# A change to a kernel

A Trainium2 kernel in raw Bass. Each change is traced through the code before it is run; then its result is given, and at the end why.

## The inputs

From the reference program:

~~~python
kernel_name = 'mk_xattn_ffn_d2_seqx_r8_87b434'
~~~

The reference program's inputs, by name, type and shape:

~~~text
x: float32 [32, 64, 512]
ctx_4096: float32 [32, 64, 512]
L0_xattn_Wq: float32 [512, 4096]
L0_xattn_bq: float32 [4096]
L0_xattn_Wkv: float32 [512, 2048]
L0_xattn_bkv: float32 [2048]
L0_xattn_Wo: float32 [4096, 512]
L0_xattn_bo: float32 [512]
L0_ffn_gate_w: float32 [512, 8]
L0_ffn_up_w: float32 [512, 1024]
L0_ffn_down_w: float32 [1024, 512]
L0_ffn_fc1_w: float32 [512, 256]
L0_ffn_fc2_w: float32 [256, 512]
L0_ffn_expert_w: float32 [256, 256]
L0_ffn_ln_gamma: float32 [512]
L0_ffn_ln_beta: float32 [512]
L1_xattn_wq: float32 [512, 512]
L1_xattn_wk: float32 [128, 512]
L1_xattn_wv: float32 [128, 512]
L1_xattn_wo: float32 [512, 512]
L1_xattn_ln_w: float32 [512]
L1_ffn_W_gate: float32 [512, 8]
L1_ffn_b_gate: float32 [8]
L1_ffn_W_e: float32 [8, 512, 512]
L1_ffn_b_e: float32 [8, 512]
~~~

## The kernel

This version passes the check below. Parts that the changes do not touch are left out, as marked.

~~~python
from contextlib import ExitStack
import concourse.bass as bass
from concourse import mybir
F32 = mybir.dt.float32
F16 = mybir.dt.float16
U32 = mybir.dt.uint32
ACT = mybir.ActivationFunctionType
ALU = mybir.AluOpType
AX = mybir.AxisListType
ds = bass.ds
P = 128
D = 512
KC = D // P
NTOK = 32 * 64
NT = NTOK // P
NC = 4
CH = NTOK // NC
TC = CH // P
BC = CH // 64
NG = 8
# ... lines 21 to 36 left out
def w(eng, sem, value):
    if not (isinstance(value, int) and value <= 0):
        eng.wait_ge(sem, value)
def build(nc, x, ctxT, wB, biasB, bo, up, down, small0, fc2, gam, bet, wq1, wkv1, wo1, lnw, we, be, bg, out):
    with ExitStack() as stack:
# ... lines 42 to 50 left out
        R2 = sb("R2", 21504)
# ... lines 52 to 55 left out
        yn = sb("yn", D, F32)
# ... lines 57 to 79 left out
        GW = 10240
# ... lines 81 to 119 left out
        x_in = [sem(f"x_in{c}") for c in range(NC)]
        const_in, gb_in, be_in, out_done = sem("const_in"), sem("gb_in"), sem("be_in"), sem("out_done")
        w_scaled, w_hi, w_lo = sem("w_scaled"), sem("w_hi"), sem("w_lo")
# ... lines 123 to 125 left out
        n_bn, n_mv, n_arg, n_ln, n_r0, n_a, n_a2, n_b, n_r = (sem("n_" + s) for s in "bn mv arg ln r0 a a2 b r".split())
        n_xn, n_hi, n_lo, n_turned, n_stored = (sem("n_" + s) for s in "xn hi lo turned stored".split())
# ... lines 128 to 133 left out
        u_mm, u_rel, u_sq, u_hi, u_lo = (sem("u_" + s) for s in "mm rel sq hi lo".split())
        g_mm, g_top, g_sum = sem("g_mm"), sem("g_top"), sem("g_sum")
        f_mm, f_rt, f_y, f_t, f_g, f_b, f_add = (sem("f_" + s) for s in "mm rt y t g b add".split())
# ... lines 137 to 141 left out
        b_t, b_tev, b_o, b_on, b_ohi, b_olo = (sem("b_" + s) for s in "t tev o on ohi olo".split())
        a_to, a_toev, a_y, a_add = (sem("a_" + s) for s in "to toev y add".split())
        r_mm, r_lg, r_top, r_idx, r_f, r_m1, r_m2, r_mask = (sem("r_" + s) for s in "mm lg top idx f m1 m2 mask".split())
# ... lines 145 to 154 left out
        def _(sp):
# ... lines 156 to 188 left out
            sp.wait_ge(bo_added, NT)
# ... lines 190 to 202 left out
            sp.wait_ge(w_lo, 48)
# ... lines 204 to 207 left out
            sp.wait_ge(out_done, 16 * NT)
        @block.gpsimd
        def _(pool):
# ... lines 211 to 217 left out
            def split(conv, src, hi, lo, scale=WS, row_scale=None):
# ... lines 219 to 226 left out
                g.tensor_scalar(hi, src, 1.0, 1.0, ALU.mult, ALU.mult).then_inc(w_hi, 1)
                pool.wait_ge(w_hi, conv + 1)
                g.tensor_tensor(lo, src, hi, ALU.subtract).then_inc(w_lo, 1)
# ... lines 230 to 236 left out
            def group_piece(k, slot, arrivals, par, j):
                alone(pool, raw_in[slot], arrivals * 16)
                off, n = ((0, 2048), (4096, 1024), (6144, 2048))[j]
                hi, lo = halves(R2, GW * par + off, n)
                split(k, raw[:, slot, 0:n], hi, lo)
            def add_bo(c):
                for t in range(c * TC, (c + 1) * TC):
                    pool.wait_ge(n_xn, t + 1)
                    g.tensor_tensor(X[:, t, :], X[:, t, :], bob, ALU.add).then_inc(bo_added, 1)
# ... lines 246 to 249 left out
            for h in range(2):
# ... lines 251 to 255 left out
                last.then_inc(w0_half if h == 0 else w_lo, 1)
# ... lines 257 to 264 left out
            pool.wait_ge(w_lo, 2)
# ... lines 266 to 282 left out
            with pool.Fori(0, 3) as i:
                for par in range(2):
                    pool.wait_ge(y_mm, i * 32 + 16 * (par + 1))
                    for j in range(3):
                        k = 3 * par + j
                        group_piece(i * 6 + 10 + k, k % 2, i * 3 + 5 + k // 2 + 1, par, j)
# ... lines 289 to 310 left out
            pool.wait_ge(n_lo, NT + TC)
            split(39, raw[:, 0, :], *halves(AW, 6144, 2048))
            for m, e in enumerate(EXPERT_ORDER):
                if m == 2:
                    pool.wait_ge(u_mm, 12 * NC)
                if m == 4:
                    pool.wait_ge(g_mm, NC)
                    g.memset(ks[:, :, :, 3, :], 0.0).then_inc(z_ready, 1)
                    g.memset(qs[:, :, 3, :], 0.0).then_inc(z_ready, 1)
                    pool.wait_ge(f_mm, 2 * NT)
                    pool.wait_ge(n_lo, 2 * NT + 1)
                    pool.wait_ge(z_ready, 3)
                    pool.wait_ge(w_lo, 44)
# ... lines 324 to 327 left out
            def add_experts(n):
                for e in range(1, NE):
# ... lines 330 to 332 left out
                    g.tensor_tensor(acc, acc, tmp[:, e % 2, :], ALU.add).then_inc(e_acc, 1)
                pool.wait_ge(e_acc, n * (NE - 1) + NE - 1)
                xt = X[:, ds(n, 1), :].rearrange("p a d -> p (a d)")
                g.tensor_tensor(xt, xt, acc, ALU.add).then_inc(x_done, 1)
            add_experts(0)
            with pool.Fori(1, NT) as n:
                add_experts(n)
        def newton(dve, s, k, n, sem_r0, sem_a, sem_a2, sem_b, sem_r):
# ... lines 341 to 346 left out
            nc.vector.tensor_scalar(a_, b_, -0.5, 1.5, ALU.mult, ALU.add).then_inc(sem_b, 1)
# ... lines 348 to 355 left out
        cbn = cstat[:, 0:24].rearrange("p (t k) -> p t k", t=TC)
        cmv = cstat[:, 24:32].rearrange("p (t k) -> p t k", t=TC)
        croot = cstat[:, 32:56]
        def chunk_stats(dve, c, tile):
            for t in range(TC):
                nc.vector.bn_stats(cbn[:, t, :], tile(t)).then_inc(n_bn, 1)
            chunk_var(dve, c)
        def chunk_var(dve, c):
            for t in range(TC):
                alone(dve, n_bn, c * TC + (t + 1))
                nc.vector.bn_aggr(cmv[:, t, :], cbn[:, t, :]).then_inc(n_mv, 1)
            dve.wait_ge(n_mv, c * TC + TC)
            nc.vector.tensor_scalar(croot[:, 0:TC], cmv[:, :, 1], EPS, None, ALU.add).then_inc(n_arg, 1)
# ... lines 369 to 372 left out
        def chunk_xn(dve, n, t, xt, buf):
            if t >= 2:
                dve.wait_ge(n_lo, n - 1)
            nc.vector.tensor_scalar(buf[:, t % 2, :], xt, cmv[:, t, 0:1], croot[:, 5 * TC + t:5 * TC + t + 1],
                                    ALU.subtract, ALU.mult).then_inc(n_xn, 1)
        def tile_lo(dve, n, par, src, turned=None):
            dve.wait_ge(n_hi, n + 1)
            w(dve, n_turned, n - 1 if turned is None else turned)
            nc.vector.tensor_tensor(xs[:, par, 1, :], src, xs[:, par, 0, :], ALU.subtract).then_inc(n_lo, 1)
        def tile_hi(act, n, par, src, turned=None):
            act.wait_ge(n_xn, n + 1)
            w(act, n_turned, n - 1 if turned is None else turned)
            nc.scalar.activation(xs[:, par, 0, :], src, ACT.Copy).then_inc(n_hi, 1)
        def tile_turn(pe, n, par, bank, stored):
            pe.wait_ge(n_lo, n + 1)
            w(pe, n_stored, stored)
            for sk in range(2 * KC):
                last = pe.transpose(banks16[bank][:, sk * P:(sk + 1) * P],
                                    xs[:, par, sk // KC, (sk % KC) * P:(sk % KC + 1) * P], ident)
            last.then_inc(n_turned, 1)
# ... lines 393 to 396 left out
        def norm_stats(dve, n, par, xt, rms=False):
            s = stat[:, 16 * par:16 * par + 16]
            nc.vector.bn_stats(s[:, 0:6], xt).then_inc(n_bn, 1)
            alone(dve, n_bn, n + 1)
            nc.vector.bn_aggr(s[:, 6:8], s[:, 0:6]).then_inc(n_mv, 1)
            dve.wait_ge(n_mv, n + 1)
            nc.vector.tensor_scalar(s[:, 8:9], s[:, 7:8], 1.0 + EPS if rms else 1.0, EPS * EPS if rms else EPS,
                                    ALU.mult, ALU.add).then_inc(n_arg, 1)
        def norm_root(act, n, par):
            root(act, stat[:, 16 * par + 8:16 * par + 14], 1, n - 24, n_arg, n_ln, n_r0)
        def norm_apply(dve, n, par, xt, buf):
            s = stat[:, 16 * par:16 * par + 16]
            newton(dve, s[:, 8:14], 1, n - 24, n_r0, n_a, n_a2, n_b, n_r)
            nc.vector.tensor_scalar(buf, xt, s[:, 6:7], s[:, 13:14], ALU.subtract, ALU.mult).then_inc(n_xn, 1)
        def attn_stat(n):
            return n * 2 + 30 if not isinstance(n, int) or n > 1 else 32 + n
        def ffn_stat(n):
            return n * 2 + 35 if not isinstance(n, int) or n < NT - 2 else 48 + n
        def attn_turn(n):
            return n * 2 + 31 if not isinstance(n, int) or n > 0 else 32
        def ffn_turn(n):
            return n * 2 + 34 if not isinstance(n, int) or n < NT - 1 else 63
        def n_is_first(n):
            return isinstance(n, int) and n == 0
        def has(n, back):
            return not isinstance(n, int) or 0 <= n - back < NT
        def x_tile(n):
            return X[:, n, :] if isinstance(n, int) else X[:, ds(n, 1), :].rearrange("p a d -> p (a d)")
        @block.tensor
        def _(pe):
            pe.wait_ge(id_ready, 1)
            for t in range(TC):
                tile_turn(pe, t, t % 2, 2 + t % 2, t - 1)
            def group3(dst, pairs, incs, last_needs=None):
                m = len(pairs) * len(PASSES)
                k = 0
                for a, b in pairs:
                    if k == m - len(PASSES) and last_needs is not None:
# ... lines 435 to 438 left out
                if incs is not None:
                    last.then_inc(incs, 1)
                return last
            def b_proj(s, c, par, j):
                n = s * 6 + j
                w(pe, p_lo, n - 1)
                if isinstance(s, int) and s < NC and j == 4:
                    pe.wait_ge(w_lo, 3 if s == 0 else s + 4)
                if j < 5:
                    W_ = WBq[par] if j < 4 else WBkv[par]
# ... lines 449 to 452 left out
                else:
                    for t in range(TC):
                        last = group3(banks[1][:, t * P:(t + 1) * P],
                                      [(lambda p, k=k: CT[:, c, p, k, t * P:(t + 1) * P],
                                        lambda p, k=k: WBkv[par][:, p, k, P:2 * P]) for k in range(KC)], None)
# ... lines 458 to 471 left out
            def b_pv(s, jb):
                pe.wait_ge(t_ev, s * 2 + jb // 2 + 1)
                if jb == 0:
                    pe.wait_ge(p_lo, s * 6 + 6)
                if jb >= 2:
                    pe.wait_ge(o_lo, s * 4 + jb - 1)
                out_v = banks[6 + jb % 2].rearrange("p (h b l) -> p h b l", h=HG, b=2)
                for bb in range(2):
                    b = 2 * jb + bb
                    for p in range(2):
                        last = pe.matmul(out_v[:, :, bb, :], V[:, b, p, :],
                                         PTb[:, b * 256:(b + 1) * 256], start=(p == 0), stop=(p == 1))
                last.then_inc(o_mm, 1)
            def b_out(s, par, t):
                pe.wait_ge(o_lo, s * 4 + t + 1)
                if t >= 2:
                    pe.wait_ge(y_add, s * 4 + t - 1)
                group3(banks[4 + t % 2], [(lambda p, h=h: oT[:, p, h, t * P:(t + 1) * P],
                                           lambda p, h=h: WBo[par][:, p, h, :]) for h in range(HG)], y_mm)
# ... lines 491 to 496 left out
            def ffn_job(c, q):
                kind, m = JOBS[q]
                if q >= 2:
                    bank_read(c, q - 2)
                if isinstance(c, int) and c == 0 and kind != UP:
                    pe.wait_ge(w_lo, 31 if kind == FC1 else 33)
                wt, src, n = {UP: (Wup, T1, KC), FC1: (Wfc1, T1, KC), EX: (Wex, xlT, 2)}[kind]
                if q == 5:
                    for t in range(TC):
                        mm = group3(banks[5][:, t * NE:(t + 1) * NE],
                                    [(lambda p, k=k: T1[:, p, k, t * P:(t + 1) * P],
                                      lambda p, k=k: Wg0[:, p, k, :]) for k in range(KC)], None)
                    mm.then_inc(g_mm, 1)
                    pe.wait_ge(u_lo, c * 12 + 4)
                group3(banks[q % 2], [(lambda p, k=k: wt[:, p, k, m * P:(m + 1) * P], lambda p, k=k: src[:, p, k, :])
                                      for k in range(n)], u_mm)
            def b_step(s, c, par, last, norm=None):
                def turn(t):
                    if norm is not None:
                        tile_turn(pe, norm + t, t % 2, 2 + t % 2, norm + t - 1)
                pe.wait_ge(p_lo, s * 6 + 5)
                b_scores(s, 0)
                b_scores(s, 1)
                if last:
                    for t in range(TC):
                        b_out(s - 1, par, t)
# ... lines 523 to 542 stand in the diff
                    if not last:
                        b_proj(*nxt, j)
                if not last and c == NC - 1:
                    pe.wait_ge(w_lo, group_ready(s))
# ... lines 547 to 551 left out
                b_pv(s, 0)
                b_pv(s, 1)
                proj(4)
                b_pv(s, 2)
                b_pv(s, 3)
                proj(5)
                for t in range(TC):
                    if not (isinstance(s, int) and s == NG * NC - 2):
                        b_out(s, par, t)
# ... lines 561 to 563 left out
                if norm is not None:
                    pe.wait_ge(n_stored, norm + TC)
            def group_ready(s):
                if isinstance(s, int):
                    return conv_of_group((s + 1) // NC, 2) + 1
                i, k = s_parts[0], s_parts[1]
                return i * 6 + (7 + 3 * (1 + (k + 1) // NC))
# ... lines 571 to 573 left out
            for j in range(6):
                if j == 2:
                    pe.wait_ge(w_lo, 1)
# ... lines 577 to 579 left out
                if j in (2, 3):
                    for t in (0, 1) if j == 2 else (2, 3):
                        tile_turn(pe, TC + t, t % 2, 2 + t % 2, TC + t - 1)
            pe.wait_ge(n_stored, 2 * TC)
            for s in range(NC):
                b_step(s, s, 0, False, (s + 2) * TC if s < 2 else None)
            with pe.Fori(0, 3) as i:
                for k in range(8):
                    s_parts[0], s_parts[1] = i, k
# ... lines 589 to 596 stand in the diff
                        pe.wait_ge(f_y, c * TC + t - 1)
                    bd, bf = (6, 7) if t % 2 == 0 else (2, 3)
                    tt = slice(t * P, (t + 1) * P)
                    if t == 0 and isinstance(c, int):
                        pe.wait_ge(w_lo, 36)
                    if t == 0:
                        pe.wait_ge(u_lo, c * 12 + 11)
                    group3(banks[bd], [(lambda p, k=k: hT[:, p, k, tt], lambda p, k=k: Wdn[:, p, k, :])
                                       for k in range(INT // P)], f_mm, (u_lo, c * 12 + 12) if t == 0 else None)
                    group3(banks[bf], [(lambda p, k=k: eoT[:, p, k, tt], lambda p, k=k: Wfc2[:, p, k, :])
                                       for k in range(2)], f_mm)
                    n = c * TC + NT + TC
                    if last and t == 0:
                        tile_turn(pe, 32, 0, 4, 32)
                    elif not last and t < 2:
                        for u in (2 * t, 2 * t + 1):
# ... lines 613 to 619 stand in the diff
            def project(n, ctx_t, tt):
                pe.wait_ge(n_stored, attn_turn(n) + 1)
                group3(banks[0], [(lambda p, k=k: tt[:, p, k, :], lambda p, k=k: Wq1[:, p, k, :]) for k in range(KC)], a_q)
                group3(banks[1][:, 0:256], [(lambda p, k=k: ctx_t(p, k), lambda p, k=k: Wkv1[:, p, k, :])
# ... lines 624 to 631 left out
            def turn_k(n):
                pe.wait_ge(a_kdup, n + 1)
                for g in range(NG):
# ... lines 635 to 660 left out
            def weigh_v(n, b):
                pe.wait_ge(b_tev, n * 2 + b + 1)
                if b == 1:
                    pe.wait_ge(b_on, n * 2 + 1)
                for blk in range(16):
                    g = blk % NG
                    for p in range(2):
                        last = pe.matmul(banks[6][:, blk * 16:(blk + 1) * 16], PT1[:, blk * P:(blk + 1) * P],
                                         V1[:, b, p, g * 16:(g + 1) * 16], start=(p == 0), stop=(p == 1))
                last.then_inc(b_o, 1)
# ... lines 671 to 686 left out
            def expert(n, e, tt):
                if isinstance(n, int) and n == 0:
                    pe.wait_ge(w_lo, 41 + EXPERT_ORDER.index(e))
                if not (isinstance(n, int) and n == 0 and e < 2):
# ... lines 691 to 693 left out
            def attn_step(n, buf, ctx_t):
                one, two, more = has(n, 1), has(n, 2), has(n, -1)
                scores(n, 0)
                if two:
                    expert(n - 2, 6, T2[buf])
                scores(n, 1)
                if two:
                    expert(n - 2, 7, T2[buf])
                if one:
                    tile_turn(pe, ffn_stat(n - 1), 0, 7, ffn_turn(n - 1))
                turn_p(n, 0)
# ... lines 705 to 722 stand in the diff
                if more:
                    turn_q(n + 1)
                if one:
                    expert(n - 1, 3, T2[1 - buf])
                if more:
# ... lines 728 to 730 left out
                if one:
                    expert(n - 1, 4, T2[1 - buf])
                    expert(n - 1, 5, T2[1 - buf])
            def ctx_tile(n):
                return lambda p, k: CT[:, n // TC, p, k, (n % TC) * P:(n % TC + 1) * P]
            pe.wait_ge(w_lo, 40)
# ... lines 737 to 742 left out
            pe.wait_ge(w_lo, 48)
# ... lines 744 to 748 left out
            for n in range(NT - 2, NT):
                attn_step(n, n % 2, ctx_tile(n + 1) if n < NT - 1 else None)
            n = NT - 1
            for e in (6, 7):
                expert(n - 1, e, T2[1 - n % 2])
            tile_turn(pe, ffn_stat(n), 0, 7, ffn_turn(n))
# ... lines 755 to 758 left out
        def _(act):
# ... lines 760 to 764 left out
            for t in range(TC):
                tile_hi(act, t, t % 2, xnB[:, t % 2, :])
# ... lines 767 to 771 left out
            def bias_col(g, a):
                return biases[:, ds(g + a, 1)] if not isinstance(g, int) else biases[:, g + a:g + a + 1]
            def proj_hi(s, g, j):
# ... lines 775 to 777 left out
                elif j == 4:
                    sc.activation(kT[:, 0, :], banks[0], ACT.Identity, bias=bias_col(g, 32)).then_inc(p_hi, 1)
                else:
                    v = banks[1].rearrange("p (t d) -> p t d", t=TC)
                    for odd in range(2):
                        for half in range(2):
                            last = sc.activation(V[64 * half:64 * half + 64, odd:BC:2, 0, :],
                                                 v[64 * odd:64 * odd + 64], ACT.Copy, scale=UN)
                    last.then_inc(p_hi, 1)
            def o_part(s, g, jb):
                alone(act, o_mm, s * 4 + jb + 1)
                sc.activation(oT[:, 0, :, jb * P:(jb + 1) * P], banks[6 + jb % 2].rearrange("p (h n) -> p h n", h=HG), ACT.Identity,
                              bias=bias_col(g, 40)).then_inc(o_hi, 1)
            def b_step(s, g, gn, last, norm=None):
# ... lines 792 to 794 left out
                def hi(t):
                    if norm is not None:
                        tile_hi(act, norm + t, t % 2, xnB[:, t % 2, :])
                def turned_x(t):
                    if norm is not None and norm < NT:
                        x_turned(norm + t, t)
                    elif norm is not None:
                        tile_store(act, norm + t, 2 + t % 2, T1[:, :, :, t * P:(t + 1) * P].rearrange("p s k n -> p (s k) n"))
# ... lines 803 to 812 left out
                if last:
                    chunk_root(act, norm // TC)
                    exp(0)
                    exp(1)
                    phi(0)
# ... lines 818 to 830 stand in the diff
                proj(0)
                phi(0)
                phi(1)
                proj(1)
# ... lines 835 to 837 left out
                if norm is not None:
                    chunk_root(act, norm // TC)
                proj(3)
                o_part(s, g, 0)
                o_part(s, g, 1)
                hi(0)
                proj(4)
                hi(1)
                o_part(s, g, 2)
                o_part(s, g, 3)
                proj(5)
                turned_x(0)
                hi(2)
                turned_x(1)
                hi(3)
                turned_x(2)
                turned_x(3)
# ... lines 855 to 857 left out
            tile_hi(act, 4, 0, xnB[:, 0, :])
            tile_hi(act, 5, 1, xnB[:, 1, :])
# ... lines 860 to 862 left out
            tile_hi(act, 6, 0, xnB[:, 0, :])
            x_turned(5, 1)
            tile_hi(act, 7, 1, xnB[:, 1, :])
# ... lines 866 to 870 left out
            for s in range(NC):
                b_step(s, 0, (s + 1) // NC, False, (s + 2) * TC if s < 2 else None)
            with act.Fori(0, 3) as i:
                for k in range(8):
                    b_step(i * 8 + (NC + k), i * 2 + (1 + k // NC), i * 2 + (1 + (k + 1) // NC), False)
            for s in range(28, 32):
                b_step(s, s // NC, (s + 1) // NC, s == 31, NT if s == 31 else None)
            act.wait_ge(y_mm, NG * NC * TC)
            def y_root(n):
                root(act, ystat[:, 8:14], 1, n, y_arg, y_ln, y_r0)
            def ffn_chunk(c, last):
                for q, (kind, m) in enumerate(JOBS):
                    act.wait_ge(u_mm, c * 12 + q + 1)
                    if kind == UP:
                        sc.activation(rel[:, m % 2, :], banks[q % 2], ACT.Relu, scale=UN).then_inc(u_rel, 1)
                        act.wait_ge(u_sq, c * 8 + m + 1)
                        sc.activation(hT[:, 0, m, :], h32, ACT.Copy).then_inc(u_hi, 1)
                    else:
                        dst = (xlT if kind == FC1 else eoT)[:, 0, m, :]
                        sc.activation(dst, banks[q % 2], ACT.Copy, scale=UN).then_inc(u_hi, 1)
                    if q == 0:
                        if not (isinstance(c, int) and c == 0):
                            y_root(c * TC - 1)
                    if q == 10:
                        if last:
                            norm_root(act, 32, 0)
                        else:
                            chunk_root(act, c + 5)
                n = c * TC + NT + TC
                def store(t):
                    tile_store(act, n + t, 4 + t % 2, T1[:, :, :, t * P:(t + 1) * P].rearrange("p s k n -> p (s k) n"))
                if last:
                    tile_hi(act, 32, 0, rel[:, 0, :])
                    tile_store(act, 32, 4, T2[1].rearrange("p s k n -> p (s k) n"))
                else:
                    tile_hi(act, n, 0, rel[:, 0, :])
                    tile_hi(act, n + 1, 1, rel[:, 1, :])
                for t in range(TC):
                    if t == 0 and not last:
                        store(0)
                        tile_hi(act, n + 2, 0, rel[:, 0, :])
                    if t < TC - 1:
                        y_root(c * TC + t)
                    if t == 0 and not last:
                        store(1)
                        tile_hi(act, n + 3, 1, rel[:, 1, :])
                    if t == 1 and not last:
                        store(2)
                        store(3)
            ffn_chunk(0, False)
            with act.Fori(1, NC - 1) as c:
                ffn_chunk(c, False)
            ffn_chunk(NC - 1, True)
            def norm_store(n, buf):
                tile_store(act, n, 7, T2[buf].rearrange("p s k n -> p (s k) n"))
# ... lines 926 to 932 left out
            def project_hi(n):
# ... lines 934 to 938 left out
                k = banks[1][:, 0:P].rearrange("p (g d) -> p g d", g=NG)
                sc.activation(ks[:, :, 0, 0, :], k, ACT.Copy)
                sc.activation(ks[:, :, 0, 1, :], k, ACT.Copy)
                for b in range(2):
                    for half in range(2):
                        last = sc.activation(V1[64 * half:64 * half + 64, b, 0, :],
# ... lines 945 to 968 left out
            def out_hi(n, b):
                act.wait_ge(b_on, n * 2 + b + 1)
                sc.activation(onh[:, b, 0, :], on32, ACT.Copy).then_inc(b_ohi, 1)
# ... lines 972 to 979 stand in the diff
                if one:
                    norm_store(ffn_turn(n - 1), 1 - buf)
                if two:
# ... lines 983 to 995 stand in the diff
                if more:
                    act.wait_ge(b_o, n * 2 + 2)
                    project_hi(n + 1)
# ... lines 999 to 1006 left out
                if has(n, -2):
                    tile_hi(act, attn_stat(n + 2), 1, yn, attn_turn(n + 1) + 1)
                if more:
# ... lines 1010 to 1012 left out
                if more:
                    turned_k(n + 1)
                norm_root(act, ffn_stat(n), 0)
                if one:
# ... lines 1017 to 1026 stand in the diff
                for k in range(2, 4):
                    attn_step(i * 2 + k, k % 2)
            for n in range(NT - 2, NT):
                attn_step(n, n % 2)
            n = NT - 1
            for e in (5, 6, 7):
                expert(n - 1, e)
            norm_store(ffn_turn(n), n % 2)
# ... lines 1035 to 1037 left out
        def _(dve):
# ... lines 1039 to 1041 left out
            def lo_of(n, t):
                tile_lo(dve, n, t % 2, xnB[:, t % 2, :])
            dve.wait_ge(x_in[0], 16)
            chunk_stats(dve, 0, x_tile)
            chunk_newton(dve, 0)
            for t in range(TC):
                xn_of(t, t, x_tile(t))
# ... lines 1049 to 1054 left out
            def bias_col(g, a):
                return biases[:, ds(g + a, 1)] if not isinstance(g, int) else biases[:, g + a:g + a + 1]
            def lo(dst, src, bias, hi, done):
                v.scalar_tensor_tensor(out=dst, in0=src, scalar=bias, in1=hi, op0=ALU.add, op1=ALU.subtract).then_inc(done, 1)
            def proj_lo(s, g, j):
# ... lines 1060 to 1062 left out
                elif j == 4:
# ... lines 1064 to 1067 left out
                        h = slice(64 * odd, 64 * odd + 64)
                        last = v.scalar_tensor_tensor(out=V[0:64, odd:BC:2, 1, :], in0=vv[h], scalar=UN,
                                                      in1=V[h, odd:BC:2, 0, :], op0=ALU.mult, op1=ALU.subtract)
                    last.then_inc(p_lo, 1)
# ... lines 1072 to 1078 stand in the diff
                def xnorm(t):
                    if norm is not None:
                        xn_of(norm + t, t, x_tile(first + t))
                def xlo(t):
                    if norm is not None:
                        lo_of(norm + t, t)
# ... lines 1085 to 1098 left out
                def prob(hf):
# ... lines 1100 to 1102 left out
                    v.tensor_reduce(sums, Eb[:, blocks(hf), :], AX.X, ALU.add).then_inc(s_sum, 1)
# ... lines 1104 to 1112 left out
                def olo(jb):
                    dve.wait_ge(o_hi, s * 4 + jb + 1)
                    cols = slice(jb * P, (jb + 1) * P)
                    lo(oT[:, 1, :, cols], banks[6 + jb % 2].rearrange("p (h n) -> p h n", h=HG), bias_col(g, 40),
                       oT[:, 0, :, cols], o_lo)
                def add(s, t):
                    dve.wait_ge(y_mm, s * 4 + t + 1)
                    if isinstance(s, int) and s < NC:
                        dve.wait_ge(bo_added, s * TC + t + 1)
                    xt = x_tile(((s if isinstance(s, int) else s_k[0]) % NC) * TC + t)
# ... lines 1123 to 1152 stand in the diff
                shift(0)
                shift(1)
                prob(0)
                proj(0)
# ... lines 1157 to 1160 left out
                stats()
                proj(2)
                proj(3)
                if norm is not None:
                    chunk_newton(dve, norm // TC)
                xnorm(0)
                xnorm(1)
                olo(0)
                olo(1)
# ... lines 1170 to 1172 left out
                olo(2)
                olo(3)
                proj(5)
                xnorm(2)
                for t in range(TC):
                    if not (isinstance(s, int) and s == NG * NC - 2):
                        add(s, t)
# ... lines 1180 to 1188 left out
            chunk_stats(dve, 1, lambda t: x_tile(TC + t))
            chunk_newton(dve, 1)
            xn_of(4, 0, x_tile(4))
            xn_of(5, 1, x_tile(5))
# ... lines 1193 to 1196 left out
            xn_of(6, 2, x_tile(6))
            lo_of(6, 2)
            xn_of(7, 3, x_tile(7))
# ... lines 1200 to 1202 left out
            for s in range(NC):
                b_step(s, 0, (s + 1) // NC, False, (s + 2) * TC if s < 2 else None)
            with dve.Fori(0, 3) as i:
                for k in range(8):
                    s_k[0] = k
                    b_step(i * 8 + (NC + k), i * 2 + (1 + k // NC), i * 2 + (1 + (k + 1) // NC), False)
            for s in range(28, 32):
                b_step(s, s // NC, (s + 1) // NC, s == 31, NT if s == 31 else None)
            dve.wait_ge(y_add, 128)
            dve.wait_ge(gb_in, 32)
            def y_stats(n):
                dve.wait_ge(f_y, n + 1)
                v.bn_stats(ystat[:, 0:6], yn).then_inc(y_bn, 1)
                alone(dve, y_bn, n + 1)
                v.bn_aggr(ystat[:, 6:8], ystat[:, 0:6]).then_inc(y_mv, 1)
                dve.wait_ge(y_mv, n + 1)
                v.tensor_scalar(ystat[:, 8:9], ystat[:, 7:8], EPS, None, ALU.add).then_inc(y_arg, 1)
            def y_norm(n):
                newton(dve, ystat[:, 8:14], 1, n, y_r0, y_a, y_a2, y_b, y_r)
                v.tensor_scalar(yn, yn, ystat[:, 6:7], ystat[:, 13:14], ALU.subtract, ALU.mult).then_inc(f_t, 1)
                dve.wait_ge(f_t, n + 1)
                v.tensor_tensor(yn, yn, gamb, ALU.mult).then_inc(f_g, 1)
            def y_add_to_x(n):
                dve.wait_ge(f_g, n + 1)
                v.tensor_tensor(yn, yn, betb, ALU.add).then_inc(f_b, 1)
                dve.wait_ge(f_b, n + 1)
                v.tensor_tensor(x_tile(n), x_tile(n), yn, ALU.add).then_inc(f_add, 1)
# ... lines 1230 to 1239 stand in the diff
                        else:
                            chunk_var(dve, c + 5)
                    if q == 6:
                        alone(dve, g_mm, c + 1)
# ... lines 1244 to 1247 left out
                        for t in range(TC):
                            mm = v.tensor_scalar(rsum[:, t:t + 1], m8[:, t * NE:t * NE + 1],
                                                 m8[:, t * NE + 1:t * NE + 2], UN2, ALU.add, ALU.mult)
# ... lines 1251 to 1264 left out
                m = c * TC + NT + TC
                def xnorm(t):
                    chunk_xn(dve, m + t, t, x_tile(c * TC + TC + t), rel)
                def xlo(t):
                    tile_lo(dve, m + t, t % 2, rel[:, t % 2, :])
                if last:
                    norm_apply(dve, 32, 0, x_tile(0), rel[:, 0, :])
                    tile_lo(dve, 32, 0, rel[:, 0, :])
# ... lines 1273 to 1280 left out
                for t in range(TC):
# ... lines 1282 to 1286 left out
                    v.scalar_tensor_tensor(out=yn, in0=banks[bd], scalar=UN, in1=h32, op0=ALU.mult, op1=ALU.add).then_inc(f_y, 1)
                    if t == TC - 1:
                        break
                    y_stats(n)
# ... lines 1291 to 1294 left out
                    y_norm(n)
                    y_add_to_x(n)
            ffn_chunk(0, False)
            with dve.Fori(1, NC - 1) as c:
                ffn_chunk(c, False)
            ffn_chunk(NC - 1, True)
            def mask_of(n):
                dve.wait_ge(r_mm, n + 1)
                v.scalar_tensor_tensor(out=lgt, in0=banks[7][:, 0:NE], scalar=UN, in1=bgb,
                                       op0=ALU.mult, op1=ALU.add).then_inc(r_lg, 1)
                alone(dve, r_lg, n + 1)
# ... lines 1306 to 1316 left out
                v.tensor_tensor(msk[:, 16:24], msk[:, 0:8], msk[:, 8:16], ALU.add).then_inc(r_mask, 1)
            def expert(n, e):
# ... lines 1319 to 1321 left out
                elif e > 2:
# ... lines 1323 to 1325 left out
                v.scalar_tensor_tensor(out=tmp[:, e % 2, :], in0=banks[2 + e % 2], scalar=UN, in1=beb[:, e, :],
                                       op0=ALU.mult, op1=ALU.add).then_inc(e_bias, 1)
# ... lines 1328 to 1331 left out
            def kv_lo(n):
                dve.wait_ge(a_kvhi, n + 1)
                v.tensor_tensor(ks[:, :, 0, 2, :], banks[1][:, 0:P].rearrange("p (g d) -> p g d", g=NG),
# ... lines 1335 to 1354 left out
            def row_sums(n, b):
                dve.wait_ge(b_exp, n * 2 + b + 1)
                v.tensor_reduce(smx[:, 16:32], E1, AX.X, ALU.add).then_inc(b_sum, 1)
# ... lines 1358 to 1368 left out
                                wide(smx[:, 32:48], 16), ALU.mult).then_inc(b_on, 1)
            def out_lo(n, b):
                dve.wait_ge(b_ohi, n * 2 + b + 1)
                v.tensor_tensor(onh[:, b, 1, :], on32, onh[:, b, 0, :], ALU.subtract).then_inc(b_olo, 1)
# ... lines 1373 to 1381 stand in the diff
                    expert(n - 2, 5)
                    expert(n - 2, 6)
                row_sums(n, 0)
                reciprocals(n, 0)
                probs_lo(n, 0)
# ... lines 1387 to 1392 stand in the diff
                probs_lo(n, 1)
                if one:
                    expert(n - 1, 0)
# ... lines 1396 to 1401 stand in the diff
                    norm_stats(dve, attn_stat(n + 2), 1, x_tile(n + 2), True)
                out_scale(n, 1)
                out_lo(n, 1)
                if more:
# ... lines 1406 to 1408 left out
                if more:
                    kv_lo(n + 1)
                if has(n, -2):
                    norm_apply(dve, attn_stat(n + 2), 1, x_tile(n + 2), yn)
                    tile_lo(dve, attn_stat(n + 2), 1, yn, attn_turn(n + 1) + 1)
# ... lines 1414 to 1416 left out
                xt = x_tile(n)
                v.scalar_tensor_tensor(out=xt, in0=banks[0], scalar=UN2, in1=xt, op0=ALU.mult, op1=ALU.add).then_inc(a_add, 1)
                alone(dve, a_add, n + 1)
                norm_stats(dve, ffn_stat(n), 0, xt, False)
                if one:
                    expert(n - 1, 4)
                norm_apply(dve, ffn_stat(n), 0, xt, yn)
            def ffn_lo(n):
# ... lines 1425 to 1435 stand in the diff
            with dve.Fori(2, NT - 2) as n:
                attn_step(n)
            attn_step(NT - 2)
            attn_step(NT - 1)
            ffn_lo(NT - 1)
            for e in (5, 6, 7):
                expert(NT - 2, e)
            mask_of(NT - 1)
            for e in range(NE):
                expert(NT - 1, e)
def kernel(**inputs):
# ... lines 1447 to 1453 left out
    ctxT = np.stack([rows(ctx[c * CH:(c + 1) * CH].T, KC) for c in range(NC)])
    Wq, Wkv, Wo = a["L0_xattn_Wq"], a["L0_xattn_Wkv"], a["L0_xattn_Wo"]
    wB = np.stack([np.concatenate([
        rows(Wq[:, g * 512:(g + 1) * 512], KC),
        rows(np.concatenate([Wkv[:, g * P:(g + 1) * P], Wkv[:, 1024 + g * P:1024 + (g + 1) * P]], 1), KC),
        rows(Wo[g * 512:(g + 1) * 512], HG)], 1) for g in range(NG)])
    biasB = np.concatenate([a["L0_xattn_bq"].reshape(32, P).T, a["L0_xattn_bkv"].reshape(16, P).T], 1)
    wo1 = a["L1_xattn_wo"].T.reshape(NG, 2, 2, HD1, D)
# ... lines 1462 to 1484 left out
~~~

## The check

Each version is built for the chip and then run in the instruction-level simulator with its race detector on. The run must end, and the outputs must be finite and agree with the reference within bounds. A version can fail by a data race, a semaphore race, a deadlock, NaN or inf, wrong values, a read of memory that it has not written, or a refusal by the build. The simulator fills memory that was never written with NaN and refuses most reads of bytes that still belong to an earlier tile.

## Change 1, to the kernel above

~~~diff
--- before.py
+++ after.py
@@ -523,20 +523,19 @@
                     pe.wait_ge(y_add, s * 4)
                     b_turn(s, 0)
                     b_turn(s, 1)
+                    b_pv(s, 0)
+                    b_pv(s, 1)
                     turn(0)
                     turn(1)
-                    b_pv(s, 0)
-                    b_pv(s, 1)
+                    b_pv(s, 2)
+                    b_pv(s, 3)
+                    b_out(s, par, 0)
+                    b_out(s, par, 1)
                     turn(2)
                     turn(3)
+                    b_out(s, par, 2)
+                    b_out(s, par, 3)
                     pe.wait_ge(n_stored, norm + TC)
-                    pe.wait_ge(w_lo, 30)
-                    ffn_job(0, 0)
-                    b_pv(s, 2)
-                    b_pv(s, 3)
-                    ffn_job(0, 1)
-                    for t in range(TC):
-                        b_out(s, par, t)
                     return
                 nxt = (s + 1, (c + 1) % NC, par if c < NC - 1 else 1 - par)
                 def proj(j):
@@ -589,8 +588,8 @@
                     b_step(i * 8 + (NC + k), k % NC, 1 - k // NC, False)
             for s in range(28, 32):
                 b_step(s, s % NC, 1, s == 31, NT if s == 31 else None)
-            def ffn_chunk(c, last, started=0):
-                for q in range(started, 12):
+            def ffn_chunk(c, last):
+                for q in range(12):
                     ffn_job(c, q)
                 for t in range(TC):
                     if t >= 2:
@@ -613,7 +612,7 @@
                             tile_turn(pe, n + u, u % 2, 4 + u % 2, n + (u - 1))
                 if not last:
                     pe.wait_ge(n_stored, n + TC)
-            ffn_chunk(0, False, started=2)
+            ffn_chunk(0, False)
             with pe.Fori(1, NC - 1) as c:
                 ffn_chunk(c, False)
             ffn_chunk(NC - 1, True)
@@ -705,18 +704,22 @@
                 if one:
                     gate(n - 1, T2[1 - buf])
                     expert(n - 1, 0, T2[1 - buf])
-                if more:
-                    w(pe, r_lg, n)
+                if more and not n_is_first(n):
+                    pe.wait_ge(r_lg, n)
                     tile_turn(pe, attn_stat(n + 1), 1, 7, attn_turn(n + 1))
                 weigh_v(n, 0)
                 if one:
                     expert(n - 1, 1, T2[1 - buf])
                 turn_p(n, 1)
+                if n_is_first(n):
+                    weigh_v(n, 1)
+                    tile_turn(pe, attn_stat(1), 1, 7, attn_turn(1))
                 if more:
                     project(n + 1, ctx_t, T2[buf])
                 else:
-                    w(pe, r_lg, n)
-                weigh_v(n, 1)
+                    pe.wait_ge(r_lg, n)
+                if not n_is_first(n):
+                    weigh_v(n, 1)
                 if one:
                     expert(n - 1, 2, T2[1 - buf])
                 turn_o(n)
@@ -818,13 +821,18 @@
                     phi(1)
                     turned(0)
                     turned(1)
-                    for half in range(2):
-                        for t in (2 * half, 2 * half + 1):
-                            hi(t)
-                        for t in (2 * half, 2 * half + 1):
-                            turned_x(t)
-                        for jb in (2 * half, 2 * half + 1):
-                            o_part(s, g, jb)
+                    hi(0)
+                    hi(1)
+                    o_part(s, g, 0)
+                    o_part(s, g, 1)
+                    turned_x(0)
+                    turned_x(1)
+                    o_part(s, g, 2)
+                    o_part(s, g, 3)
+                    hi(2)
+                    hi(3)
+                    turned_x(2)
+                    turned_x(3)
                     return
                 exp(0)
                 exp(1)
@@ -972,8 +980,6 @@
             def attn_step(n, buf):
                 one, two, more = has(n, 1), has(n, 2), has(n, -1)
                 exponentials(n, 0)
-                if n_is_first(n):
-                    tile_hi(act, attn_stat(1), 1, yn)
                 if two:
                     expert(n - 2, 5)
                     expert(n - 2, 6)
@@ -983,13 +989,19 @@
                     expert(n - 2, 7)
                 turned_p(n, 0)
                 exponentials(n, 1)
-                if more:
+                if n_is_first(n):
+                    y_root(NT - 1)
+                elif more:
                     norm_store(attn_turn(n + 1), buf)
                 out_hi(n, 0)
                 if one:
                     expert(n - 1, 0)
                     expert(n - 1, 1)
                 turned_p(n, 1)
+                if n_is_first(n):
+                    norm_root(act, attn_stat(1), 1)
+                    tile_hi(act, attn_stat(1), 1, yn)
+                    norm_store(attn_turn(1), buf)
                 if has(n, -2):
                     norm_root(act, attn_stat(n + 2), 1)
                 out_hi(n, 1)
@@ -1017,10 +1029,8 @@
                     expert(n - 1, 4)
                 tile_hi(act, ffn_stat(n), 0, yn, ffn_turn(n - 1) + 1 if one else 33)
             project_hi(0)
-            y_root(NT - 1)
             turned_q(0)
             turned_k(0)
-            norm_root(act, attn_stat(1), 1)
             for n in range(2):
                 attn_step(n, n % 2)
             with act.Fori(0, 6) as i:
@@ -1072,7 +1082,9 @@
             def b_step(s, g, gn, last, norm=None):
                 first = None if norm is None else norm % NT
                 def stats():
-                    if norm is not None:
+                    if isinstance(s, int) and s == NG * NC - 2:
+                        chunk_stats(dve, NC, x_tile)
+                    elif norm is not None:
                         if norm < NT:
                             dve.wait_ge(x_in[norm // TC], 16)
                         chunk_stats(dve, norm // TC, lambda t: x_tile(first + t))
@@ -1123,30 +1135,33 @@
                     v.scalar_tensor_tensor(out=xt, in0=banks[4 + t % 2], scalar=UN2, in1=xt,
                                            op0=ALU.mult, op1=ALU.add).then_inc(y_add, 1)
                 if last:
-                    stats()
                     shift(0)
+                    add(s - 1, 0)
                     shift(1)
                     prob(0)
-                    add(s - 1, 0)
+                    add(s - 1, 1)
                     prob(1)
                     plo(0)
                     plo(1)
-                    add(s - 1, 1)
+                    add(s - 1, 2)
+                    add(s - 1, 3)
                     chunk_newton(dve, norm // TC)
                     xnorm(0)
                     xnorm(1)
-                    add(s - 1, 2)
-                    add(s - 1, 3)
                     xlo(0)
                     xlo(1)
                     olo(0)
                     olo(1)
                     xnorm(2)
                     xnorm(3)
+                    olo(2)
+                    olo(3)
+                    add(s, 0)
                     xlo(2)
                     xlo(3)
-                    olo(2)
-                    olo(3)
+                    for t in range(1, TC):
+                        add(s, t)
+                    return
                     for t in range(TC):
                         add(s, t)
                     return
@@ -1230,10 +1245,10 @@
             def ffn_chunk(c, last):
                 first = isinstance(c, int) and c == 0
                 for q, (kind, m) in enumerate(JOBS):
-                    if q in (1, 2, 3) and not first:
-                        (y_stats, y_norm, y_add_to_x)[q - 1](c * TC - 1)
-                    if 5 <= q < 9 and not last:
-                        v.bn_stats(cbn[:, q - 5, :], x_tile(c * TC + TC + (q - 5))).then_inc(n_bn, 1)
+                    if q in (1, 5, 6) and not first:
+                        {1: y_stats, 5: y_norm, 6: y_add_to_x}[q](c * TC - 1)
+                    if 6 <= q < 10 and not last:
+                        v.bn_stats(cbn[:, q - 6, :], x_tile(c * TC + TC + (q - 6))).then_inc(n_bn, 1)
                     if q == 10:
                         if last:
                             norm_stats(dve, 32, 0, x_tile(0), True)
@@ -1373,9 +1388,6 @@
             def attn_step(n):
                 one, two, more = has(n, 1), has(n, 2), has(n, -1)
                 less_max(n, 0)
-                if n_is_first(n):
-                    norm_apply(dve, attn_stat(1), 1, x_tile(1), yn)
-                    tile_lo(dve, attn_stat(1), 1, yn)
                 if one:
                     ffn_lo(n - 1)
                 if two:
@@ -1387,6 +1399,9 @@
                 if two:
                     expert(n - 2, 7)
                 less_max(n, 1)
+                if n_is_first(n):
+                    y_stats(NT - 1)
+                    y_norm(NT - 1)
                 if one:
                     mask_of(n - 1)
                 row_sums(n, 1)
@@ -1396,6 +1411,11 @@
                 out_scale(n, 0)
                 out_lo(n, 0)
                 reciprocals(n, 1)
+                if n_is_first(n):
+                    y_add_to_x(NT - 1)
+                    norm_stats(dve, attn_stat(1), 1, x_tile(1), True)
+                    norm_apply(dve, attn_stat(1), 1, x_tile(1), yn)
+                    tile_lo(dve, attn_stat(1), 1, yn)
                 if one:
                     expert(n - 1, 1)
                 if has(n, -2):
@@ -1425,11 +1445,6 @@
                 tile_lo(dve, ffn_stat(n), 0, yn, ffn_turn(n - 1) + 1 if has(n, 1) else 33)
             q_lo(0)
             kv_lo(0)
-            y_stats(NT - 1)
-            y_norm(NT - 1)
-            y_add_to_x(NT - 1)
-            dve.wait_ge(f_add, NT)
-            norm_stats(dve, attn_stat(1), 1, x_tile(1), True)
             attn_step(0)
             dve.wait_ge(be_in, 16)
             attn_step(1)
~~~

### Trace

1. Hunks in order.
- PE last `b_step`: reorders `b_pv`, `turn` and `b_out` (banks 2 to 7). It drops `pe.wait_ge(w_lo, 30)`, `ffn_job(0, 0)` and `ffn_job(0, 1)`.
- PE `ffn_chunk`: `started` goes, so all 12 jobs run in the chunk.
- PE `attn_step`: for n = 0, tile 33's turn (bank 7) moves behind `weigh_v(0, 1)`.
- ACT last `b_step`: reorders `hi`, `o_part`, `turned_x`.
- ACT `attn_step`: `y_root(NT - 1)`, `norm_root(33)`, `tile_hi(33)` and `norm_store(33)` move inside step 0.
- DVE `stats()`: chunk 4 statistics move to s = 30.
- DVE last `b_step`: reorders adds, `xlo`, `olo`, and leaves a dead tail after `return`.
- DVE `ffn_chunk`: y work moves to q 1, 5, 6 and `bn_stats` to q 6 to 9.
- DVE `attn_step(0)`: takes in the y work of tile 15 and norm 33. `dve.wait_ge(f_add, NT)` goes.

2. Can the last `b_step` lock up? s = 31, norm = 16. PE issues scores, then `b_out(30, t)`; t = 2 needs y_add 121 and t = 3 needs 122. DVE gives 121 after `shift(0)` and 122 after `prob(0)`. PE then needs y_add 124. DVE reaches it after `plo(1)`, which needs only ACT's `phi`, and those stand ahead of `turned(0)`. `b_pv(31, 0)` and `(31, 1)` then fill banks 6 and 7. `turn(0)` needs n_lo 17: DVE `xlo(0)` waits for n_hi 17 from ACT `hi(0)`, which stands before `o_part(0)`. No cycle so far.

3. Second half of that step. `b_pv(2)` needs o_lo 125, given by `olo(0)` after `o_part(0)`. ACT `turned_x(0)` and `turned_x(1)` need turns already issued. `o_part(2)` and `o_part(3)` follow `b_pv(2)` and `b_pv(3)`. DVE `add(31, 0)` needs y_mm 125, from `b_out(31, par, 0)` placed ahead of `turn(2)`. `xlo(2)` then gives n_lo 19 for `turn(2)`, and n_stored 17 comes from `turned_x(0)`. `b_out(2)` needs y_add 125 and `b_out(3)` needs 126; both adds come. Bank 6 is rewritten only after `olo(0)`. The step ends with y_add 128, as `dve.wait_ge(y_add, 128)` expects.

4. Are chunk 4's statistics taken too early at s = 30? They read x_tile(0..3). Their last attention addition is in step 28, issued on DVE before step 30. Step 30's own deferred adds concern chunk 2. `chunk_var` waits n_bn 17 to 20, the right counts, and `stats()` no longer runs at s = 31. ACT's `chunk_root` in step 31 waits on n_arg. The move holds.

5. `ffn_job(0, 0)` now runs as the first job of `ffn_chunk(0, False)`. Its weight operand is `Wup` if the job is UP. Which jobs are UP? The table `JOBS` is left out, but at q == 5 PE waits `pe.wait_ge(u_lo, c * 12 + 4)`, the results of jobs 0 to 3. EX reads `xlT`, which FC1 makes; a wait for four fits FC1 at q = 2, 3 and UP at q = 0, 1. Also, the old code guarded jobs 0 and 1 by w_lo 30, below FC1's 31.

6. Who orders the writes of `Wup` before those reads? In `ffn_job` the wait is `if isinstance(c, int) and c == 0 and kind != UP: pe.wait_ge(w_lo, 31 if kind == FC1 else 33)`. It excludes UP. The deleted `pe.wait_ge(w_lo, 30)` was the guard for UP.

7. What is the highest w_lo value PE has waited for before then? `group_ready` in the loop gives `i * 6 + (7 + 3 * (1 + (k + 1) // NC))`. At i = 0, k = 3 this is 13; at i = 1, k = 7 it is 22; at i = 2, k = 7 (s = 27) it is 12 + 7 + 9 = 28. For s = 28 to 30, c is 0 to 2, so the condition `c == NC - 1` fails. Step 31 is last and never calls it. PE has seen 28 at most.

8. Which conversions produce 29 and 30? Pool's loop runs `group_piece(i * 6 + 10 + k, ...)` with numbers 10 to 27, so group 7 ends at w_lo 28. Conversions 28 and 29 follow, ahead of what FC1 awaits at 31. They fit `Wup`, whose old guard was 30. The calls themselves are in lines left out (289 to 310).

9. Could another chain carry the order? PE's last wait before the chunk is `pe.wait_ge(n_stored, norm + TC)`, incremented by ACT. ACT and DVE in step 31 wait on n_xn, n_turned, n_hi, o_mm, o_hi, y_mm and others, none from Pool. DVE awaits `bo_added` only for s < NC. The added `for q in range(12)` brings no wait, and `bank_read` is called only for q >= 2. So Pool's final `tensor_tensor(lo, src, hi, ...)` into `Wup` is unordered with PE's ldweights and matmul reads. The engines are independent and meet only through semaphores, as the Trainium skill's architecture page says. Pool being early in time gives no edge.

10. DVE `ffn_chunk`. For c ≥ 1, `y_stats` stays at q = 1 and ACT's `y_root` is after job 0; `y_norm` at q = 5 precedes any write of `yn` in this chunk. `bn_stats` at q 6 to 9 still precedes `chunk_var` at q = 10. It reads the next chunk's tiles, which the y additions of this chunk do not touch. Nothing fails.

11. Attention step 0. DVE: `less_max(0, 1)`, then `y_stats`, then `y_norm`, which waits for ACT's `y_root`. ACT reaches that after `exponentials(0, 1)`, which needs `less_max(0, 1)`. PE `turn_p(0, 1)` follows `probs_lo(0, 1)`; `weigh_v(0, 1)` needs b_on 1 from `out_scale(0, 0)`. Tile 33: DVE n_xn 34 after ACT `norm_root`; ACT `tile_hi`; DVE `tile_lo`; PE turn; ACT store gives n_stored 34 for `project(1)`. No cycle.

12. Does losing `f_add` 16 expose x_tile(15) or `yn`? The next DVE op is `bn_stats` on x_tile(1), followed by a wait on its own n_bn 34. That completes behind the addition on a strict FIFO queue before `norm_apply` rewrites `yn`. Whether `gamb` or `betb` shares bytes with step 0 buffers is in lines left out.

13. Weighing. The reordering in steps 2, 3, 10 and 11 appears consistent. The removed w_lo 30 guard leaves the first two UP jobs reading `Wup` with PE ordered only to w_lo 28. The forecast is that the race detector reports Pool's write of `Wup` against PE's read at the start of `ffn_chunk(0)`. The remaining doubt is the unseen conversion code and job table.

Verdict before the run: it fails with a data race (chance of passing: 14 in 100).

### Result

The version failed with a data race.

~~~text
RaceCondition: Single-core race (core 0)
READ(R2) without proper synchronization with prior op WRITE(R2) which is Pool instruction #111, but this READ is only synchronized with Pool instructions through #109.
Prior Instruction I-420 :  PL TensorScalarPtr out=[dt.float16@R2_set:[[21504, 128], [1, 2048]]] in=[dt.float32@R3_set:[[4096, 128], [1, 2048]], 1, 1] op0=AluOpType.mult reverse0=False op1=AluOpType.mult reverse1=False apply_transpose=False is_tensor_scalar_addr=False is_scalar_tensor_tensor=False is_tensor_tensor_scan=False negate_second_output=False  update:S[w_hi]++1
Current Instruction I-5291 :  PE Matmult wait:S[n_stored]>=20 out=[dt.float32@bank0_set:[[512, 128], [1, 512]]] in=[dt.float16@R4_set+2048:[[13312, 128], [1, 512]], dt.float16@R2_set:[[21504, 128], [1, 128]]] start_tensor_calc=True stop_tensor_calc=False tile_size=(128, 128) tile_position=(0, 0) 
~~~

## Trying a fix

Steps 6 to 9 found this fault: I-5291 reads `Wup` in R2 with `n_stored` 20, while Pool's #111, I-420, the `hi` write of `split`, lies beyond the #109 PE knows. PE needs `w_lo` 30 before job 0; once, ahead of chunk 0, covers every UP job.

~~~diff
--- before.py
+++ after.py
@@ -613,4 +613,5 @@
                 if not last:
                     pe.wait_ge(n_stored, n + TC)
+            pe.wait_ge(w_lo, 30)
             ffn_chunk(0, False)
             with pe.Fori(1, NC - 1) as c:
~~~

A `w_lo` count of 30 comes after both conversions that likely fill `Wup`, and each `lo` follows its `hi`, so the reads are ordered. The wait stands after every `b_out`, later than the deleted one, so Pool should not depend on PE going further. The remaining risk is a second fault hidden so far: the moved tile 15 and tile 33 work in attention step 0, where some buffers and waits are left out. Chance of passing: 82 in 100.

The patched version passed the check.

The run confirms that a wait for `w_lo` 30 ahead of chunk 0 closes the race; the patched version was not run on a chip. It cures the fault and gives up no part of the change. That `Wup` lies in `R2` is stated in the try as fact, but is a likely reading of left-out lines. A wait in `ffn_job` for UP jobs at c = 0 would also serve. No run tested the change's other hunks alone.

## Why change 1 failed

The deciding rule, that engines meet only through semaphores and unsynchronised access to one memory is a hazard, is on the Trainium skill's architecture page. Before the change, the last `b_step`'s own wait for `w_lo` 30, just ahead of the first feed-forward job, protected these reads. A chip has no ordering here either. Whether Pool would in practice be late enough for stale weights is not run.

The trace in hindsight. Steps 6, 7 and 9 decided it, and they hold. The recount agrees: 7 + 6 = 13, 6 + 7 + 9 = 22 and 12 + 7 + 9 = 28.

Step 9 picks out Pool's "final `tensor_tensor(lo, src, hi, ...)`", while the message names a `mult` write of the form that `split` gives `hi`. The same missing wait leaves both open.

Steps 5 and 8 rested on the left-out `JOBS` and conversion calls. The message settles that `R2` is read before being ordered. The patched version keeps every other hunk, so the reorderings closed in steps 2, 3, 4, 10, 11 and 12, including the loss of the `f_add` wait, raised no complaint in the simulator. That settles nothing about the chip.

To carry over. When jobs move out of a block whose wait is deleted with them, check which semaphore value the new place has already waited for, and whether the job's own conditional wait excludes that kind, as `kind != UP` does here.
